# A change to a kernel

A Trainium2 kernel in raw Bass. Each change is traced through the code before it is run; then its result is given, and at the end why.

## The inputs

From the reference program:

~~~python
kernel_name = 'mk_flamingo_gated_d1_seqx_r8_b4b61e'
~~~

The reference program's inputs, by name, type and shape:

~~~text
x: float32 [16, 128, 128]
ctx_2048: float32 [16, 128, 256]
mask_BxS2_fk1: float32 [16, 128]
g_xattn: float32 [1]
g_ffn: float32 [1]
L0_xattn_W_src: float32 [256, 256]
L0_xattn_b_src: float32 [256]
L0_xattn_W_tgt: float32 [128, 128]
L0_xattn_b_tgt: float32 [128]
L0_xattn_W_out: float32 [128, 256]
L0_xattn_b_out: float32 [128]
L0_ffn_w1: float32 [8, 352, 128]
L0_ffn_w2: float32 [8, 128, 352]
L0_ffn_w3: float32 [8, 352, 128]
L0_ffn_new_w1: float32 [1, 352, 128]
L0_ffn_new_w2: float32 [1, 128, 352]
L0_ffn_new_w3: float32 [1, 352, 128]
L0_ffn_gate_weight: float32 [8, 128]
L0_ffn_new_gate_weight: float32 [1, 128]
L0_ffn_gate_bias: float32 [1]
~~~

## The kernel

This version passes the check below. Parts that the changes do not touch are left out, as marked.

~~~python
from contextlib import ExitStack
import concourse.bass as bass
from concourse import mybir
ALU = mybir.AluOpType
ACT = mybir.ActivationFunctionType
# ... lines 6 to 11 stand in the diff
FC = 2
H, HD = 8, 16
HP = 32
UN = 4
NG = NB // UN
GT = UN * P
NE, HID = 9, 352
# ... lines 19 to 25 stand in the diff
TOP_EPS = 1e-20
KNEE = 8.0
# ... lines 28 to 36 stand in the diff
        def ps(name, shape):
            return ctx.enter_context(nc.psum_tensor(name, shape, F32))
# ... lines 39 to 45 stand in the diff
        w_out, w_outg = sb("w_out", [P, 2, D]), sb("w_outg", [P, 2, D])
        b_key, b_qry = sb("b_key", [P, 1]), sb("b_qry", [P, 1])
# ... lines 48 to 54 stand in the diff
        xs = sb("xs", [P, NB, D])
# ... lines 56 to 62 stand in the diff
        vals = sb("vals", [P, NB, D])
        q_cur = sb("q_cur", [P, UN, P])
        v_cur = sb("v_cur", [P, UN, H, HP])
        mx = sb("mx", [P, 2, H])
        shifted, probs = sb("shifted", [P, 2, H, P]), sb("probs", [P, 2, H, P])
        probsT = sb("probsT", [P, 2, H, P])
        oT = sb("oT", [P, 2, 2, P])
        rden, upd, updT = sb("rden", [P, 2, H]), sb("upd", [P, 2, D]), sb("updT", [P, 2, P])
        st2, mv2, ve2, rs2 = sb("st2", [P, 2, 6]), sb("mv2", [P, 2, 2]), sb("ve2", [P, 2]), sb("rs2", [P, 2])
# ... lines 72 to 86 stand in the diff
        bank = [score_ps[:, i // 2, UN * (i % 2):UN * (i % 2) + UN, :] for i in range(4)]
        bank += [pt_ps[:, 0, :, :], pt_ps[:, 1, :, :]]
        bank = [b.rearrange("p a t -> p (a t)") for b in bank] + [ps_a[:, :], ps_b[:, :]]
# ... lines 90 to 96 stand in the diff
        stats1, var1, rstd1, ln1 = sem("stats1"), sem("var1"), sem("rstd1"), sem("ln1")
        xn1_turned, xn1_copied = sem("xn1_turned"), sem("xn1_copied")
        v_mm, k_mm, q_mm, r_mm = sem("v_mm"), sem("k_mm"), sem("q_mm"), sem("r_mm")
        v_done, k_done, q_done, r_done = sem("v_done"), sem("k_done"), sem("q_done"), sem("r_done")
        kh_pool, kh_dve, kh_act, res_done, bias_set = sem("kh_pool"), sem("kh_dve"), sem("kh_act"), sem("res_done"), sem("bias_set")
        cur_set, scores, maxed, shift, prob = sem("cur_set"), sem("scores"), sem("maxed"), sem("shift"), sem("prob")
        pt_a, pt_b, pt_copied, pv, o_copied = sem("pt_a"), sem("pt_b"), sem("pt_copied"), sem("pv"), sem("o_copied")
        o_turned, rdened, normed, u_turned, u_copied = (sem(n) for n in ("o_turned", "rdened", "normed", "u_turned", "u_copied"))
        o_mm, x2_done, x2_kept, var2, rstd2, ln2, l_turned, l_copied = (sem(n) for n in (
# ... lines 106 to 113 stand in the diff
                step(k, k)
            with eng.Fori(1, NG) as g:
                for r in range(UN):
                    step(g * UN + r, r)
            for k in range(NB, NB + 3):
                step(k, k % UN)
        def on(k, lag):
# ... lines 121 to 126 stand in the diff
            sp.dma_start(cst[:], consts).then_inc(ld_first, 16)
            sp.dma_start(w_src[:], w_srcT).then_inc(ld_first, 16)
            sp.dma_start(w_tgt[:], w_tgtT).then_inc(ld_first, 16)
            with sp.Fori(0, NG // 2) as i:
# ... lines 131 to 147 stand in the diff
            act.dma_start(mask_b[:], mask.partition_broadcast(P)).then_inc(ld_mask, 16)
            act.dma_start(b_key[:], b_src[0:D].rearrange("(p o) -> p o", o=1)).then_inc(ld_mask, 16)
            act.dma_start(b_qry[:], b_tgt.rearrange("(p o) -> p o", o=1)).then_inc(ld_mask, 16)
            act.dma_start(mask_t[:], maskT).then_inc(ld_mask, 16)
            act.dma_start(b_val[:], b_src[D:2 * D].partition_broadcast(P)).then_inc(ld_mask, 16)
# ... lines 153 to 155 left out
            for n in range(1, NG):
                act.dma_start(xs[:, n * UN:(n + 1) * UN, :], x[n * UN:(n + 1) * UN].rearrange("b t d -> t b d")).then_inc(ld_x[n], 16)
            act.dma_start(gate_w[:], gateT).then_inc(ld_gate, 16)
            act.dma_start(gate_bb[:], gate_b.partition_broadcast(P)).then_inc(ld_gate, 16)
# ... lines 160 to 165 left out
            with act.Fori(0, NG // 2) as i:
                for r in range(2):
# ... lines 168 to 170 left out
                    nc.scalar.copy(xn1T[:, r, :], ps_a[:, :]).then_inc(xn1_copied, 1)
                    act.wait_ge(k_done, j + 2)
                    for h in range(KH_DVE, H):
                        last = nc.scalar.activation(kheads[:, h, bass.ds(j * GT, GT)], kT[:, r, :], ACT.Copy,
                                                    scale=head_rows[:, h:h + 1])
                    last.then_inc(kh_act, 1)
            def step(k, r):
                if on(k, 1):
                    b, q = k - 1, (r - 1) % 2
                    if after(b, 2):
                        act.wait_ge(pv, b - 1)
                    act.wait_ge(pt_a, b + 1)
                    nc.scalar.copy(probsT[:, q, 0:UN, :], pt_ps[:, 0, :, :]).then_inc(pt_copied, 1)
                    act.wait_ge(pt_b, b + 1)
                    nc.scalar.copy(probsT[:, q, UN:H, :], pt_ps[:, 1, :, :]).then_inc(pt_copied, 1)
                if on(k, 3):
                    b = k - 3
                    act.wait_ge(l_turned, b + 1)
                    nc.scalar.copy(xn2T[:, bass.ds(b * P, P)], ps_a[:, 0:P]).then_inc(l_copied, 1)
                if on(k, 2):
                    b = k - 2
                    act.wait_ge(u_turned, b + 1)
                    if after(b, 2):
                        act.wait_ge(o_mm, b - 1)
                    nc.scalar.copy(updT[:, r % 2, :], ps_b[:, 0:P]).then_inc(u_copied, 1)
                if on(k, 1):
                    b = k - 1
                    act.wait_ge(pv, b + 1)
                    if after(b, 2):
                        act.wait_ge(o_turned, b - 1)
                    nc.scalar.copy(oT[:, (r - 1) % 2, :, :], ps_a[:, 0:2 * P].rearrange("p (a t) -> p a t", a=2)).then_inc(o_copied, 1)
                if on(k, 0):
                    act.wait_ge(shift, k + 1)
# ... lines 204 to 209 stand in the diff
                nc.scalar.copy(lgT[:, g * GT:(g + 1) * GT], bank[g][0:NE, :]).then_inc(lg_copied, 1)
            act.wait_ge(lg_biased, 2)
# ... lines 212 to 226 stand in the diff
            pool.wait_ge(scaled_w, 2)
            for j in range(NG):
                here = slice(j * UN, (j + 1) * UN)
                pool.wait_ge(var1, j + 1)
                nc.gpsimd.tensor_tensor(rs1[:, here], ve1[:, here], minus_half[:], ALU.pow).then_inc(rstd1, 1)
            with pool.Fori(0, NG // 2) as i:
                for r in range(2):
                    j = i * 2 + r
                    pool.wait_ge(k_done, j + 2)
                    for h in range(KH_POOL):
                        last = nc.gpsimd.tensor_tensor(kheads[:, h, bass.ds(j * GT, GT)], kT[:, r, :],
                                                       head_rows[:, h:h + 1].to_broadcast([P, GT]), ALU.mult)
                    last.then_inc(kh_pool, 1)
                    pool.wait_ge(r_done, j + 2)
                    here = xs[:, bass.ds(j * UN, UN), :]
                    nc.gpsimd.tensor_tensor(here, here, b_resg[:].unsqueeze(1).to_broadcast([P, UN, D]), ALU.add).then_inc(res_done, 1)
            def step(k, r):
                if on(k, 0):
                    if after(k, UN):
                        pool.wait_ge(pv, k - UN + 1)
                    nc.gpsimd.tensor_copy(q_cur[:, r, :], qT[:, bass.ds(k * P, P)])
                    nc.gpsimd.tensor_tensor(v_cur[:, r, :, 0:HD], vals[:, bass.ds(k, 1), :].rearrange("p o (h d) -> p (o h) d", h=H),
                                            mask_t[:, bass.ds(k, 1)].unsqueeze(1).to_broadcast([P, H, HD]), ALU.mult)
                    nc.gpsimd.tensor_copy(v_cur[:, r, :, HD:HD + 1], live_t[:, bass.ds(k, 1)].unsqueeze(1).to_broadcast([P, H, 1])).then_inc(cur_set, 1)
                if on(k, 3):
                    b, q = k - 3, (r - 3) % 2
                    pool.wait_ge(var2, b + 1)
                    nc.gpsimd.tensor_tensor(rs2[:, q:q + 1], ve2[:, q:q + 1], minus_half[:, 0:1], ALU.pow).then_inc(rstd2, 1)
            pool.wait_ge(v_done, NG + 1)
# ... lines 256 to 261 stand in the diff
            def link(ins):
                links[0] += 1
# ... lines 264 to 270 stand in the diff
                dve.wait_ge(ld_x[j], 16)
                for b in range(j * UN, (j + 1) * UN):
                    nc.vector.bn_stats(st1[:, b, :], xs[:, b, :]).then_inc(stats1, 1)
                dve.wait_ge(stats1, (j + 1) * UN)
                for b in range(j * UN, (j + 1) * UN):
                    last = nc.vector.bn_aggr(mv1[:, b, :], st1[:, b, :])
                link(last)
                here = slice(j * UN, (j + 1) * UN)
                nc.vector.tensor_scalar(ve1[:, here], mv1[:, here, 1], LN_EPS, None, ALU.add).then_inc(var1, 1)
            with dve.Fori(0, NG // 2) as i:
                for r in range(2):
# ... lines 282 to 284 left out
                    for b in range(UN):
                        last = nc.vector.tensor_scalar(xn1[:, r, b, :], xs[:, bass.ds(j * UN + b, 1), :].rearrange("p o d -> p (o d)"),
                                                       mv1[:, bass.ds(j * UN + b, 1), 0:1].rearrange("p o c -> p (o c)"), rs1[:, bass.ds(j * UN + b, 1)], ALU.subtract, ALU.mult)
                    last.then_inc(ln1, 1)
                    if r == 0:
                        dve.wait_ge(ld_mask, 5 * 16)
                    here, cols = bass.ds(j * UN, UN), bass.ds(j * GT, GT)
                    dve.wait_ge(v_mm, j + 1)
                    nc.vector.tensor_tensor(vals[:, here, :], bank[0].rearrange("p (b d) -> p b d", b=UN),
                                            b_val[:].unsqueeze(1).to_broadcast([P, UN, D]), ALU.add).then_inc(v_done, 1)
# ... lines 295 to 298 left out
                    nc.vector.scalar_tensor_tensor(kT[:, r, :], bank[1], b_key[:, 0:1], mask_b[:, cols], ALU.add, ALU.mult).then_inc(k_done, 1)
                    dve.wait_ge(k_done, j + 2)
                    for h in range(KH_POOL, KH_DVE):
                        last = nc.vector.tensor_scalar(kheads[:, h, bass.ds(j * GT, GT)], kT[:, r, :], head_rows[:, h:h + 1], None, ALU.mult)
                    last.then_inc(kh_dve, 1)
                    dve.wait_ge(q_mm, j + 1)
                    nc.vector.scalar_tensor_tensor(qT[:, cols], bank[2], b_qry[:, 0:1], mask_b[:, cols], ALU.add, ALU.mult).then_inc(q_done, 1)
# ... lines 306 to 311 stand in the diff
                    b, q = k - 2, r % 2
                    dve.wait_ge(o_turned, b + 1)
                    turned = ps_b[:, 0:2 * P].rearrange("p (h c) -> p h c", h=H)
                    nc.vector.reciprocal(rden[:, q, :], turned[:, :, HD]).then_inc(rdened, 1)
                    dve.wait_ge(rdened, b + 1)
                    if after(b, 2):
                        dve.wait_ge(u_turned, b - 1)
                    nc.vector.tensor_tensor(upd[:, q, :].rearrange("p (h d) -> p h d", h=H), turned[:, :, 0:HD],
                                            rden[:, q, :].unsqueeze(2).to_broadcast([P, H, HD]), ALU.mult).then_inc(normed, 1)
# ... lines 321 to 326 stand in the diff
                    q = r % 2
                    dve.wait_ge(scores, k + 1)
                    nc.vector.tensor_reduce(mx[:, q, :], score_ps[:, q, :, :], AX.X, ALU.max).then_inc(maxed, 1)
                    dve.wait_ge(maxed, k + 1)
                    if after(k, 2):
                        dve.wait_ge(prob, k - 1)
                    nc.vector.tensor_tensor(shifted[:, q, :, :], score_ps[:, q, :, :], mx[:, q, :].unsqueeze(2).to_broadcast([P, H, P]),
                                            ALU.subtract).then_inc(shift, 1)
                if on(k, 2):
                    b, q = k - 2, r % 2
                    here = xs[:, bass.ds(b, 1), :].rearrange("p o d -> p (o d)")
                    dve.wait_ge(o_mm, b + 1)
                    if after(b, 2):
                        dve.wait_ge(ln2, b - 1)
                    nc.vector.tensor_tensor(x2[:, q, :], ps_b[:, 2 * P:3 * P], here, ALU.add).then_inc(x2_done, 1)
                    dve.wait_ge(x2_done, b * 3 + 1)
                    nc.vector.bn_stats(st2[:, q, :], x2[:, q, :]).then_inc(x2_done, 1)
                    dve.wait_ge(x2_done, b * 3 + 2)
                    nc.vector.tensor_scalar(here, x2[:, q, :], 1.0, None, ALU.mult).then_inc(x2_kept, 1)
                    nc.vector.bn_aggr(mv2[:, q, :], st2[:, q, :]).then_inc(x2_done, 1)
                    dve.wait_ge(x2_done, b * 3 + 3)
                    nc.vector.tensor_scalar(ve2[:, q:q + 1], mv2[:, q, 1:2], LN_EPS, None, ALU.add).then_inc(var2, 1)
            dve.wait_ge(res_done, NG)
            turns(dve, step)
            dve.wait_ge(x2_kept, NB)
# ... lines 352 to 357 left out
            nc.vector.tensor_tensor(z[:], logits, gate_bb[:].unsqueeze(1).to_broadcast([P, NB, NE]), ALU.add).then_inc(lg_biased, 1)
            dve.wait_ge(lg_biased, 1)
            nc.vector.tensor_scalar(high3, z[:], KNEE, None, ALU.max).then_inc(lg_biased, 1)
# ... lines 361 to 367 left out
            link(nc.vector.tensor_tensor(key[:], key[:], high3, ALU.add))
            for choice in (one, two):
                link(nc.vector.tensor_reduce(best[:], key[:], AX.X, ALU.max))
                link(nc.vector.tensor_tensor(pick[:], key[:], wide(best), ALU.is_equal))
                link(nc.vector.tensor_tensor(pick[:], pick[:], low_first.unsqueeze(1).to_broadcast([P, NB, NE]), ALU.mult))
                link(nc.vector.tensor_reduce(first[:], pick[:], AX.X, ALU.max))
# ... lines 374 to 402 stand in the diff
            pe.wait_ge(scaled_w, 1)
            with pe.Fori(0, NG // 2) as i:
                for r in range(2):
                    j = i * 2 + r
                    pe.wait_ge(ld_ctx[r], i * 16 + 16)
                    pe.wait_ge(v_done, j + 1)
                    for b in range(UN):
                        for f in range(FC):
                            last = nc.tensor.matmul(bank[0][:, b * P:(b + 1) * P], ctx_r[:, r, f, b * P:(b + 1) * P], w_src[:, f, D:2 * D],
                                                    start=(f == 0), stop=(f == FC - 1))
                    last.then_inc(v_mm, 1)
                    pe.wait_ge(k_done, j + 1)
                    for f in range(FC):
                        last = nc.tensor.matmul(bank[1], w_src[:, f, 0:D], ctx_r[:, r, f, :], start=(f == 0), stop=(f == FC - 1))
                    last.then_inc(k_mm, 1)
                    pe.wait_ge(ln1, j + 1)
                    pe.wait_ge(xn1_copied, j + 1)
                    for b in range(UN):
                        last = nc.tensor.transpose(ps_a[:, b * P:(b + 1) * P], xn1[:, r, b, :], ident)
                    last.then_inc(xn1_turned, 1)
                    pe.wait_ge(xn1_copied, j + 2)
                    pe.wait_ge(q_done, j + 1)
                    nc.tensor.matmul(bank[2], w_tgt[:], xn1T[:, r, :], start=True, stop=True).then_inc(q_mm, 1)
                    pe.wait_ge(r_done, j + 1)
                    for b in range(UN):
                        last = nc.tensor.matmul(bank[3][:, b * P:(b + 1) * P], xn1T[:, r, b * P:(b + 1) * P], w_outg[:, 0, :], start=True, stop=True)
                    last.then_inc(r_mm, 1)
            def step(k, r):
                if on(k, 0):
# ... lines 432 to 435 left out
                    for half in range(2):
                        dst = score_ps[:, q, half * UN:(half + 1) * UN, :]
                        nc.tensor.matmul(dst, q_cur[:, r, :], kheads[:, half * UN:(half + 1) * UN, bass.ds(k * P, P)], start=True, stop=False)
                        last = nc.tensor.matmul(dst, share[:], bias_b[:, bass.ds(k * P, P)].unsqueeze(1).to_broadcast([P, UN, P]),
                                                start=False, stop=True)
                    last.then_inc(scores, 1)
                if on(k, 2):
# ... lines 443 to 446 left out
                    for a in range(2):
                        last = nc.tensor.transpose(ps_b[:, a * P:(a + 1) * P], oT[:, q, a, :], ident)
                    last.then_inc(o_turned, 1)
                if on(k, 1):
                    b, q = k - 1, (r - 1) % 2
                    pe.wait_ge(prob, b + 1)
                    for half, done in enumerate((pt_a, pt_b)):
                        if after(b, 1):
                            pe.wait_ge(pt_copied, b * 2 - 1 + half)
                        for h in range(UN):
                            last = nc.tensor.transpose(pt_ps[:, half, h, :], probs[:, q, half * UN + h, :], ident)
# ... lines 458 to 469 left out
                if on(k, 1):
                    b, q, place = k - 1, (r - 1) % 2, (r - 1) % UN
                    if after(b, 2):
                        pe.wait_ge(l_copied, b - 1)
                    for h in range(H):
                        pe.wait_ge(pt_copied, b * 2 + 1 + h // UN) if h % UN == 0 else None
                        row = HP * (h % UN)
                        last = nc.tensor.matmul(ps_a[row:row + HP, (h // UN) * P:(h // UN + 1) * P], v_cur[:, place, h, :], probsT[:, q, h, :],
                                                start=True, stop=True, tile_position=(0, row))
                    last.then_inc(pv, 1)
# ... lines 480 to 483 left out
            pe.wait_ge(kh_pool, NG + 2)
            pe.wait_ge(kh_dve, NG)
            pe.wait_ge(kh_act, NG + 2)
            pe.wait_ge(bias_set, 2)
            turns(pe, step)
            pe.wait_ge(ld_gate, 2 * 16)
            pe.wait_ge(l_copied, NB)
            for g in range(NG):
                nc.tensor.matmul(bank[g][0:NE, :], gate_w[:], xn2T[:, g * GT:(g + 1) * GT], start=True, stop=True).then_inc(lg_mm, 1)
            pe.wait_ge(lg_copied, NG)
# ... lines 494 to 517 stand in the diff
    import numpy as np
    import concourse.bacc as bacc
    from concourse.bass_utils import run_bass_kernel_spmd
    def split(a):
        return a.reshape(-1, P, a.shape[1]).transpose(1, 0, 2)
    ew1 = np.concatenate([L0_ffn_w1, L0_ffn_new_w1], axis=0)
    ew2 = np.concatenate([L0_ffn_w2, L0_ffn_new_w2], axis=0)
# ... lines 525 to 535 stand in the diff
        "mask": np.asarray(mask_BxS2_fk1).reshape(-1),
        "maskT": np.asarray(mask_BxS2_fk1).T,
        "g2": np.concatenate([g_xattn, g_ffn]),
        "consts": consts,
        "w_srcT": split(np.asarray(L0_xattn_W_src).T),
# ... lines 541 to 545 left out
        "w13T": np.stack([ew1.transpose(0, 2, 1), ew3.transpose(0, 2, 1)], axis=2),
        "w2T": w2_rows.reshape(NE, NC, P, D).transpose(0, 2, 1, 3),
        "gateT": np.concatenate([L0_ffn_gate_weight, L0_ffn_new_gate_weight], axis=0).T,
        "gate_b": np.concatenate([np.zeros(NE - 1, np.float32), L0_ffn_gate_bias]),
    }
    arrays = {"in_" + k: np.ascontiguousarray(v) for k, v in arrays.items()}
# ... lines 552 to 557 stand in the diff
~~~

## The check

Each version is built for the chip and then run in the instruction-level simulator with its race detector on. The run must end, and the outputs must be finite and agree with the reference within bounds. A version can fail by a data race, a semaphore race, a deadlock, NaN or inf, wrong values, a read of memory that it has not written, or a refusal by the build. The simulator fills memory that was never written with NaN and refuses most reads of bytes that still belong to an earlier tile. The race detector takes semaphore waits and drains, with what follows from them, as order. Queue order serves between TensorE's matmuls and transposes, except in the row-tile case below; on another engine it does not order a compute instruction's write after an earlier compute instruction's read, whatever the distance. It also counts as data races, when nothing orders them, two engines on one PSUM bank and 32-partition quadrant, reads included; two matmuls from different row tiles of one tiling mode into one bank and quadrant; and two Pool instructions in which different Q7 cores both read or both write the same 16 partitions, the cores being counted from each operand's start partition. A wait on an engine's compute instruction covers its earlier compute instructions. Most reads of SBUF or PSUM bytes last written under another tensor's name are refused, padding included.

## Change 1, to the kernel above

~~~diff
--- before.py
+++ after.py
@@ -6,6 +6,7 @@
 AX = mybir.AxisListType
 F32 = mybir.dt.float32
 BF16 = mybir.dt.bfloat16
+I32 = mybir.dt.int32
 P = 128
 NB = 16
 D = 128
@@ -19,7 +20,11 @@
 CH = [(0, 128), (128, 128), (256, 96)]
 NC = len(CH)
 KH_POOL, KH_DVE = 2, 5
-WR = 3
+NT = 2 * NB + NE - 1
+TR = 8
+RW = D + 4
+C_ID, C_WEIGHT = D, D + 1
+NOWHERE = 1 << 20
 SCALE = HD ** -0.5
 MASKED = -1.0e30
 LN_EPS = 1e-5
@@ -28,9 +33,10 @@
 FLOOR = -88.72
 STRETCH = 1024.0
 TAKEN = -1.0e6
-NCONST = P + H + NE
+CONSTS = {"ident": P, "head_rows": H, "low_first": NE, "tile_first": NB, "experts_below": NE * NE, "tiles": NT, "rows_below": P}
+NCONST = sum(CONSTS.values())
 def build(nc, x, ctxT, mask, maskT, g2, consts, w_srcT, b_src, w_tgtT, b_tgt, w_outT, b_out,
-          w13T, w2T, gateT, gate_b, out):
+          w13T, w2T, gateT, gate_b, x_rows, y_rows, out):
     with ExitStack() as ctx:
         def sb(name, shape, dt=F32):
             return ctx.enter_context(nc.sbuf_tensor(name, shape, dt))
@@ -39,7 +45,11 @@
         def sem(name):
             return ctx.enter_context(nc.semaphore(name))
         cst = sb("cst", [P, NCONST])
-        ident, head_rows, low_first = cst[:, 0:P], cst[:, P:P + H], cst[:, P + H:NCONST]
+        at, part = 0, {}
+        for name, width in CONSTS.items():
+            part[name] = cst[:, at:at + width]
+            at += width
+        ident, head_rows, low_first = part["ident"], part["head_rows"], part["low_first"]
         gates, tgates = sb("gates", [P, 2]), sb("tgates", [P, 2])
         w_src = sb("w_src", [P, FC, 2 * D])
         w_tgt = sb("w_tgt", [P, D])
@@ -48,7 +58,9 @@
         b_val = sb("b_val", [P, D])
         b_res, b_resg = sb("b_res", [P, D]), sb("b_resg", [P, D])
         mask_t, live_t = sb("mask_t", [P, NB]), sb("live_t", [P, NB])
-        mask_b = sb("mask_b", [P, NB * P])
+        stage = sb("stage", [P, 2, NB, RW])
+        room = stage[:].rearrange("p c b w -> p (c b w)")
+        mask_b = room[:, 0:NB * P]
         bias_b = sb("bias_b", [P, NB * P], BF16)
         share = sb("share", [P, P], BF16)
         minus_half = sb("minus_half", [P, UN])
@@ -56,7 +68,7 @@
         st1, mv1 = sb("st1", [P, NB, 6]), sb("mv1", [P, NB, 2])
         ve1, rs1 = sb("ve1", [P, NB]), sb("rs1", [P, NB])
         xn1, xn1T = sb("xn1", [P, 2, UN, D]), sb("xn1T", [P, 2, GT])
-        ctx_r = sb("ctx_r", [P, 2, FC, GT])
+        ctx_r = room[:, NB * P:NB * P + 2 * FC * GT].rearrange("p (r f t) -> p r f t", r=2, f=FC)
         kT = sb("kT", [P, 2, GT])
         qT = sb("qT", [P, NB * P])
         kheads = sb("kheads", [P, H, NB * P])
@@ -72,15 +84,28 @@
         x2, xn2 = sb("x2", [P, 2, D]), sb("xn2", [P, 2, D])
         xn2T = sb("xn2T", [P, NB * P])
         gate_w, gate_bb = sb("gate_w", [P, NE]), sb("gate_bb", [P, NE])
-        lgT = sb("lgT", [NE, NB * P])
+        lgT = qT[0:NE, :]
         z, sig, key, pick = (sb(n, [P, NB, NE]) for n in ("z", "sig", "key", "pick"))
         one, two, cw = (sb(n, [P, NB, NE]) for n in ("one", "two", "cw"))
+        both = sb("both", [P, NB, NE], BF16)
         high = sb("high", [P, NB * NE + 1])
         best, first, total = (sb(n, [P, NB]) for n in ("best", "first", "total"))
-        w13 = sb("w13", [P, WR, 2, HID])
-        w2 = sb("w2", [P, WR, NC, D])
-        gated = shifted[:].rearrange("p a h t -> p (a h t)")[:, 0:NC * GT].rearrange("p (c t) -> p c t", c=NC)
-        hidT = probs[:].rearrange("p a h t -> p (a h t)")[:, 0:NC * GT].rearrange("p (c t) -> p c t", c=NC)
+        rows_below, ones = sb("rows_below", [P, P], BF16), sb("ones", [P, P], BF16)
+        filled, below = sb("filled", [P, NE, NB]), sb("below", [P, NE, NE])
+        tiles_of, start, end, first_row = (sb(n, [P, NE]) for n in ("tiles_of", "start", "end", "first_row"))
+        slot_f, slot = sb("slot_f", [P, 2, NB]), sb("slot", [P, 2, NB], I32)
+        passed, expert_f = sb("passed", [1, NT, NE]), sb("expert_f", [1, NT])
+        expert_of = sb("expert_of", [1, NT], I32)
+        pad_row = sb("pad_row", [P, RW])
+        xg, xgT, ids, no_id = sb("xg", [P, TR, RW]), sb("xgT", [P, 2, P]), sb("ids", [P, TR], I32), sb("no_id", [P, 1], I32)
+        flat = [t[:].rearrange("p a h t -> p (a h t)") for t in (shifted, probs)] + [kheads[:].rearrange("p h t -> p (h t)")]
+        gated, hid = (flat[0][:, i * 2 * HID:(i + 1) * 2 * HID].rearrange("p (r h) -> p r h", r=2) for i in range(2))
+        hidT = flat[1][:, 0:2 * NC * P].rearrange("p (r c t) -> p r c t", r=2, c=NC)
+        yt = flat[1][:, 2 * NC * P:2 * NC * P + TR * D].rearrange("p (r d) -> p r d", r=TR)
+        n13, n2 = NE * 2 * HID, NE * NC * D
+        w13 = flat[2][:, 0:n13].rearrange("p (e a h) -> p e a h", e=NE, a=2)
+        w2 = flat[2][:, n13:n13 + n2].rearrange("p (e c d) -> p e c d", e=NE, c=NC)
+        ys = flat[2][:, n13 + n2:n13 + n2 + 2 * NB * D].rearrange("p (c b d) -> p c b d", c=2, b=NB)
         score_ps = ps("score_ps", [P, 2, H, P])
         pt_ps = ps("pt_ps", [P, 2, UN, P])
         ps_a, ps_b = ps("ps_a", [P, GT]), ps("ps_b", [P, GT])
@@ -90,7 +115,10 @@
         ld_first, ld_out, ld_mask, ld_gate = (sem(n) for n in ("ld_first", "ld_out", "ld_mask", "ld_gate"))
         ld_x = [sem(f"ld_x{n}") for n in range(NG)]
         ld_ctx = [sem(f"ld_ctx{n}") for n in range(2)]
-        ld_w = [sem(f"ld_w{n}") for n in range(WR)]
+        ld_w13, ld_w2, st_pad, st_rows = sem("ld_w13"), sem("ld_w2"), sem("st_pad"), sem("st_rows")
+        ld_tile = [sem(f"ld_tile{n}") for n in range(TR)]
+        st_y = [sem(f"st_y{n}") for n in range(TR)]
+        ld_y = [sem(f"ld_y{n}") for n in range(NG)]
         st_out = sem("st_out")
         dve_chain, act_chain, pool_set = sem("dve_chain"), sem("act_chain"), sem("pool_set")
         scaled_w = sem("scaled_w")
@@ -106,8 +134,13 @@
             "o_mm", "x2_done", "x2_kept", "var2", "rstd2", "ln2", "l_turned", "l_copied"))
         lg_mm, lg_copied, lg_turned, lg_biased, sig_exp = (sem(n) for n in (
             "lg_mm", "lg_copied", "lg_turned", "lg_biased", "sig_exp"))
-        h1_mm, h3_mm, silu_done, hid_done, y_mm, y_added = (sem(n) for n in (
-            "h1_mm", "h3_mm", "silu_done", "hid_done", "y_mm", "y_added"))
+        ids_copied = sem("ids_copied")
+        pad_set, staged, ids_set, chosen, ranked, slots_set, table_set = (sem(n) for n in (
+            "pad_set", "staged", "ids_set", "chosen", "ranked", "slots_set", "table_set"))
+        x_turned, x_copied, h1_mm, h3_mm, silu_done, hid_done = (sem(n) for n in (
+            "x_turned", "x_copied", "h1_mm", "h3_mm", "silu_done", "hid_done"))
+        ha_turned, hb_turned, ha_copied, hb_copied, y_mm, y_done, y_added = (sem(n) for n in (
+            "ha_turned", "hb_turned", "ha_copied", "hb_copied", "y_mm", "y_done", "y_added"))
         block = ctx.enter_context(nc.Block())
         def turns(eng, step):
             for k in range(UN):
@@ -121,6 +154,16 @@
             return not isinstance(k, int) or 0 <= k - lag < NB
         def after(b, n):
             return not isinstance(b, int) or b >= n
+        def tile_turns(eng, step):
+            for k in range(TR):
+                step(k, k, 0)
+            with eng.Fori(1, NT // TR) as i:
+                for r in range(TR):
+                    step(i * TR + r, r, i)
+            for k in range(NT, NT + 2):
+                step(k, k % TR, k // TR)
+        def has(k, lag):
+            return not isinstance(k, int) or 0 <= k - lag < NT
         @block.sync
         def _(sp):
             sp.dma_start(xs[:, 0:UN, :], x[0:UN].rearrange("b t d -> t b d")).then_inc(ld_x[0], 16)
@@ -131,17 +174,27 @@
                 for r in range(2):
                     sp.wait_ge(r_mm, i * 2 + r + 1)
                     sp.dma_start(ctx_r[:, r, :, :], ctxT[:, :, bass.ds((i * 2 + r) * GT, GT)]).then_inc(ld_ctx[r], 16)
-            for e in range(WR):
-                sp.dma_start(w13[:, e, :, :], w13T[e]).then_inc(ld_w[e], 16)
-                sp.dma_start(w2[:, e, :, :], w2T[e]).then_inc(ld_w[e], 16)
-            with sp.Fori(1, NE // WR) as i:
-                for e in range(WR):
-                    sp.wait_ge(y_mm, (i * WR + e - WR + 1) * NG + 1)
-                    sp.dma_start(w13[:, e, :, :], w13T[bass.ds(i * WR + e, 1)].rearrange("o p a b -> (o p) a b")).then_inc(ld_w[e], 16)
-                    sp.dma_start(w2[:, e, :, :], w2T[bass.ds(i * WR + e, 1)].rearrange("o p a b -> (o p) a b")).then_inc(ld_w[e], 16)
-            with sp.Fori(0, NG) as g:
-                sp.wait_ge(y_added, g + (NE - 1) * NG + 2)
-                sp.dma_start(out[bass.ds(g * UN, UN)].rearrange("b t d -> t b d"), xs[:, bass.ds(g * UN, UN), :]).then_inc(st_out, 16)
+            sp.wait_ge(pad_set, 2)
+            sp.dma_start(x_rows.rearrange("(n p) w -> p n w", p=P), pad_row[:].unsqueeze(1).to_broadcast([P, NT, RW])).then_inc(st_pad, 16)
+            sp.wait_ge(scores, NB)
+            sp.dma_start(w13, w13T.rearrange("e p a b -> p e a b")).then_inc(ld_w13, 16)
+            sp.dma_start(w2, w2T.rearrange("e p a b -> p e a b")).then_inc(ld_w2, 16)
+            sp.wait_ge(st_rows, 2 * NB * 16)
+            for r in range(TR):
+                sp.dma_start(xg[:, r, :], x_rows[r * P:(r + 1) * P]).then_inc(ld_tile[r], 16)
+            with sp.Fori(1, NT // TR) as i:
+                for r in range(TR):
+                    sp.wait_ge(st_y[r], i * 16)
+                    sp.dma_start(xg[:, r, :], x_rows[bass.ds((i * TR + r) * P, P)]).then_inc(ld_tile[r], 16)
+            for r in range(TR):
+                sp.wait_ge(st_y[r], (NT // TR) * 16)
+            y_tok = y_rows.rearrange("(c b t) d -> t c b d", c=2, t=P)
+            for g in range(NG):
+                for c in range(2):
+                    sp.dma_start(ys[:, c, g * UN:(g + 1) * UN, :], y_tok[:, c, g * UN:(g + 1) * UN, :]).then_inc(ld_y[g], 16)
+            for g in range(NG):
+                sp.wait_ge(y_added, 2 * g + 2)
+                sp.dma_start(out[g * UN:(g + 1) * UN].rearrange("b t d -> t b d"), xs[:, g * UN:(g + 1) * UN, :]).then_inc(st_out, 16)
             sp.wait_ge(st_out, 16 * NG)
         @block.scalar
         def _(act):
@@ -204,6 +257,11 @@
                     if after(k, 2):
                         act.wait_ge(pt_b, k - 1)
                     nc.scalar.activation(probs[:, r % 2, :, :], shifted[:, r % 2, :, :], ACT.Exp, scale=SCALE).then_inc(prob, 1)
+                if on(k, 3):
+                    b = k - 3
+                    act.wait_ge(ln2, b + 1)
+                    nc.scalar.copy(stage[:, :, bass.ds(b, 1), 0:D].rearrange("p c o d -> p (c o) d"),
+                                   xn2[:, (r - 3) % 2, :].unsqueeze(1).to_broadcast([P, 2, D])).then_inc(staged, 1)
             turns(act, step)
             for g in range(NG):
                 act.wait_ge(lg_mm, g + 1)
@@ -212,15 +270,35 @@
             nc.scalar.activation(sig[:], z[:], ACT.Exp, scale=-1.0).then_inc(sig_exp, 1)
             nc.scalar.activation(high[:], high[:], ACT.Exp, scale=-1.0).then_inc(sig_exp, 1)
             nc.scalar.preload_act_table(ACT.Silu)
-            with act.Fori(0, NE * NG) as u:
-                for c, (_, cn) in enumerate(CH):
-                    act.wait_ge(h1_mm, u * NC + c + 1)
-                    act.wait_ge(hid_done, u * NC + c + 1)
-                    nc.scalar.activation(gated[0:cn, c, :], bank[c][0:cn, :], ACT.Silu).then_inc(silu_done, 1)
+            act.wait_ge(table_set, 1)
+            def tile(k, r, i):
+                if has(k, 1):
+                    t, q = k - 1, (r - 1) % 2
+                    act.wait_ge(h1_mm, t + 1)
+                    if not isinstance(t, int) or t >= 2:
+                        act.wait_ge(hid_done, t - 1)
+                    nc.scalar.activation(gated[:, q, :], bank[q][:, 0:HID], ACT.Silu).then_inc(silu_done, 1)
+                if has(k, 2):
+                    t, q = k - 2, r % 2
+                    act.wait_ge(ha_turned, t + 1)
+                    if not isinstance(t, int) or t >= 2:
+                        act.wait_ge(y_mm, t - 1)
+                    nc.scalar.copy(hidT[:, q, 0:2, :], bank[4][:, 0:2 * P].rearrange("p (c t) -> p c t", c=2)).then_inc(ha_copied, 1)
+                if has(k, 0):
+                    act.wait_ge(x_turned, k + 1)
+                    if not isinstance(k, int) or k >= 2:
+                        act.wait_ge(h3_mm, k - 1)
+                    nc.scalar.copy(xgT[:, r % 2, :], bank[6][:, 0:P]).then_inc(x_copied, 1)
+            tile_turns(act, tile)
         @block.gpsimd
         def _(pool):
             nc.gpsimd.memset(minus_half[:], -0.5)
             nc.gpsimd.memset(share[:], 1.0 / P)
+            nc.gpsimd.memset(no_id[:], 0)
+            nc.gpsimd.memset(ones[:], 1.0)
+            nc.gpsimd.memset(pad_row[:], 0.0).then_inc(pad_set, 1)
+            pool.wait_ge(pad_set, 1)
+            nc.gpsimd.iota(pad_row[:, C_ID:C_ID + 1].bitcast(I32), pattern=[[0, 1]], base=NOWHERE, channel_multiplier=1).then_inc(pad_set, 1)
             nc.gpsimd.memset(v_cur[:], 0.0).then_inc(pool_set, 1)
             pool.wait_ge(pool_set, 1)
             pool.wait_ge(ld_first, 3 * 16)
@@ -256,6 +334,29 @@
             pool.wait_ge(q_done, NG + 1)
             pool.wait_ge(bias_set, 2)
             turns(pool, step)
+            pool.wait_ge(staged, NB)
+            nc.gpsimd.iota(stage[:, :, :, C_ID:C_ID + 1].bitcast(I32).rearrange("p c b o -> p (c b o)"), pattern=[[P, 2 * NB]], base=0, channel_multiplier=1).then_inc(ids_set, 1)
+            pool.wait_ge(ids_set, 1)
+            pool.wait_ge(st_pad, 16)
+            pool.wait_ge(slots_set, 2)
+            for c in range(2):
+                for b in range(NB):
+                    pool.indirect_dma_start(x_rows[:, :], bass.IndirectOffsetOnAxis(ap=slot[:, c, b:b + 1], axis=0), stage[:, c, b, :], None,
+                                            bounds_check=NT * P - 1, oob_is_err=False).then_inc(st_rows, 16)
+            last_row = pool.to_reg(2 * NB * P - 1)
+            def tile(k, r, i):
+                if has(k, 0):
+                    if has(k, 1):
+                        pool.wait_ge(ids_copied, k)
+                    pool.wait_ge(y_done, k + 1)
+                    nc.gpsimd.tensor_tensor(ids[:, r:r + 1], xg[:, r, C_ID:C_ID + 1].bitcast(I32), no_id[:], ALU.add).then_inc(ids_copied, 1)
+                if has(k, 1):
+                    place = (r - 1) % TR
+                    if isinstance(k, int) and k == NT:
+                        pool.wait_ge(ids_copied, NT)
+                    pool.indirect_dma_start(y_rows[:, :], bass.IndirectOffsetOnAxis(ap=ids[:, place:place + 1], axis=0), yt[:, place, :], None,
+                                            bounds_check=last_row, oob_is_err=False).then_inc(st_y[place], 16)
+            tile_turns(pool, tile)
         @block.vector
         def _(dve):
             links = [0]
@@ -264,7 +365,7 @@
                 ins.then_inc(dve_chain, 1)
                 dve.wait_ge(dve_chain, links[0])
             for s, places in ((v_done, 1), (k_done, 1), (q_done, 1), (r_done, 1), (xn1_copied, 1), (kh_pool, 2), (kh_act, 2),
-                              (y_mm, 1), (y_added, 1)):
+                              ):
                 dve.sem_inc(s, places)
             nc.vector.memset(high[:, NB * NE:NB * NE + 1], KNEE).then_inc(r_mm, 2)
             for j in range(NG):
@@ -306,6 +407,7 @@
                     dve.wait_ge(r_mm, j + 3)
                     nc.vector.tensor_tensor(xs[:, here, :], bank[3].rearrange("p (b d) -> p b d", b=UN), xs[:, here, :], ALU.add).then_inc(r_done, 1)
             nc.vector.tensor_scalar(bias_b[:], mask_b[:], 0.0, MASKED, ALU.is_equal, ALU.mult).then_inc(bias_set, 1)
+            nc.vector.tensor_copy(rows_below[:], part["rows_below"])
             nc.vector.tensor_scalar(live_t[:], mask_t[:], 0.0, None, ALU.not_equal).then_inc(bias_set, 1)
             def step(k, r):
                 if on(k, 2):
@@ -321,6 +423,8 @@
                 if on(k, 3):
                     b, q = k - 3, (r - 3) % 2
                     dve.wait_ge(rstd2, b + 1)
+                    if after(b, 2):
+                        dve.wait_ge(staged, b - 1)
                     nc.vector.tensor_scalar(xn2[:, q, :], x2[:, q, :], mv2[:, q, 0:1], rs2[:, q:q + 1],
                                             ALU.subtract, ALU.mult).then_inc(ln2, 1)
                 if on(k, 0):
@@ -374,29 +478,66 @@
                 link(nc.vector.tensor_tensor(choice[:], pick[:], wide(first), ALU.is_equal))
                 if choice is one:
                     link(nc.vector.scalar_tensor_tensor(key[:], one[:], TAKEN, key[:], ALU.mult, ALU.add))
-            link(nc.vector.tensor_tensor(one[:], one[:], two[:], ALU.add))
-            link(nc.vector.tensor_tensor(cw[:], one[:], sig[:], ALU.mult))
+            nc.vector.tensor_tensor(both[:], one[:], two[:], ALU.add).then_inc(chosen, 1)
+            dve.wait_ge(chosen, 1)
+            link(nc.vector.tensor_tensor(cw[:], both[:], sig[:], ALU.mult))
             link(nc.vector.tensor_reduce(total[:], cw[:], AX.X, ALU.add))
             link(nc.vector.tensor_scalar(total[:], total[:], TOP_EPS, None, ALU.add))
             link(nc.vector.reciprocal(total[:], total[:]))
             link(nc.vector.tensor_scalar(total[:], total[:], tgates[:, 1:2], None, ALU.mult))
             link(nc.vector.tensor_tensor(cw[:], cw[:], wide(total), ALU.mult))
-            link(nc.vector.memset(first[:], 0.0))
-            nc.vector.memset(best[:], 0.0).then_inc(hid_done, NC)
-            with dve.Fori(0, NE) as e:
-                with dve.Fori(0, NG) as g:
-                    for c, (_, cn) in enumerate(CH):
-                        n = e * (NG * NC) + g * NC + c
-                        dve.wait_ge(silu_done, n + 1)
-                        dve.wait_ge(h3_mm, n + 1)
-                        dve.wait_ge(y_mm, e * NG + g + 1)
-                        nc.vector.tensor_tensor(hidT[0:cn, c, :], gated[0:cn, c, :], bank[NC + c][0:cn, :], ALU.mult).then_inc(hid_done, 1)
-                    dve.wait_ge(y_mm, e * NG + g + 2)
-                    for b in range(UN):
-                        here = xs[:, bass.ds(g * UN + b, 1), :].rearrange("p o d -> p (o d)")
-                        weight = cw[:].rearrange("p b e -> p (b e)")[:, bass.ds(g * (UN * NE) + b * NE + e, 1)]
-                        last = nc.vector.scalar_tensor_tensor(here, bank[6][:, b * P:(b + 1) * P], weight, here, ALU.mult, ALU.add)
-                    last.then_inc(y_added, 1)
+            dve.wait_ge(staged, NB)
+            for c, choice in enumerate((one, two)):
+                link(nc.vector.tensor_tensor(pick[:], choice[:], cw[:], ALU.mult))
+                link(nc.vector.tensor_reduce(stage[:, c, :, C_WEIGHT], pick[:], AX.X, ALU.add))
+            dve.wait_ge(ranked, 2)
+            rank = bank[5][:, 0:NB * NE].rearrange("p (b e) -> p b e", b=NB)
+            link(nc.vector.tensor_tensor(filled[:], bank[6][:, 0:NE].unsqueeze(2).to_broadcast([P, NE, NB]),
+                                         part["tile_first"].unsqueeze(1).to_broadcast([P, NE, NB]), ALU.is_gt))
+            link(nc.vector.tensor_reduce(tiles_of[:], filled[:], AX.X, ALU.add))
+            link(nc.vector.tensor_tensor(below[:], part["experts_below"].rearrange("p (e f) -> p e f", e=NE),
+                                         tiles_of[:].unsqueeze(1).to_broadcast([P, NE, NE]), ALU.mult))
+            link(nc.vector.tensor_reduce(start[:], below[:], AX.X, ALU.add))
+            nc.vector.tensor_tensor(end[:], start[:], tiles_of[:], ALU.add)
+            link(nc.vector.tensor_scalar(first_row[:], start[:], float(P), None, ALU.mult))
+            link(nc.vector.tensor_tensor(key[:], rank, first_row[:].unsqueeze(1).to_broadcast([P, NB, NE]), ALU.add))
+            for c, choice in enumerate((one, two)):
+                link(nc.vector.tensor_tensor(pick[:], choice[:], key[:], ALU.mult))
+                link(nc.vector.tensor_reduce(slot_f[:, c, :], pick[:], AX.X, ALU.add))
+                nc.vector.tensor_copy(slot[:, c, :], slot_f[:, c, :]).then_inc(slots_set, 1)
+            link(nc.vector.tensor_tensor(passed[:], part["tiles"][0:1].unsqueeze(2).to_broadcast([1, NT, NE]),
+                                         end[0:1].unsqueeze(1).to_broadcast([1, NT, NE]), ALU.is_ge))
+            link(nc.vector.tensor_reduce(expert_f[:], passed[:], AX.X, ALU.add))
+            nc.vector.tensor_scalar(expert_of[:], expert_f[:], NE - 1.0, None, ALU.min).then_inc(table_set, 1)
+            def tile(k, r, i):
+                if has(k, 2):
+                    t, q = k - 2, r % 2
+                    dve.wait_ge(hb_turned, t + 1)
+                    if not isinstance(t, int) or t >= 2:
+                        dve.wait_ge(y_mm, t - 1)
+                    n = CH[2][1]
+                    nc.vector.tensor_copy(hidT[0:n, q, 2, :], bank[5][0:n, 0:P]).then_inc(hb_copied, 1)
+                if has(k, 1):
+                    t, q = k - 1, (r - 1) % 2
+                    dve.wait_ge(silu_done, t + 1)
+                    dve.wait_ge(h3_mm, t + 1)
+                    if not isinstance(t, int) or t >= 2:
+                        dve.wait_ge(hb_turned, t - 1)
+                    nc.vector.tensor_tensor(hid[:, q, :], gated[:, q, :], bank[2 + q][:, 0:HID], ALU.mult).then_inc(hid_done, 1)
+                if has(k, 2):
+                    t, place = k - 2, (r - 2) % TR
+                    turn = i if r >= 2 else i - 1
+                    dve.wait_ge(y_mm, t + 1)
+                    if not isinstance(k, int) or t >= TR:
+                        dve.wait_ge(st_y[place], turn * 16)
+                    nc.vector.tensor_scalar(yt[:, place, :], bank[7][:, 0:D], xg[:, place, C_WEIGHT:C_WEIGHT + 1], None, ALU.mult).then_inc(y_done, 1)
+            tile_turns(dve, tile)
+            for g in range(NG):
+                here = slice(g * UN, (g + 1) * UN)
+                dve.wait_ge(ld_y[g], 2 * 16)
+                for c in range(2):
+                    nc.vector.tensor_tensor(xs[:, here, :], xs[:, here, :], ys[:, c, here, :], ALU.add).then_inc(y_added, 1)
+                    dve.wait_ge(y_added, 2 * g + c + 1)
         @block.tensor
         def _(pe):
             pe.wait_ge(ld_first, 3 * 16)
@@ -494,24 +635,55 @@
             for b in range(NB):
                 last = nc.tensor.transpose(bank[4][:, b * NE:(b + 1) * NE], lgT[:, b * P:(b + 1) * P], ident[0:NE, 0:NE])
             last.then_inc(lg_turned, 1)
-            pe.wait_ge(lg_biased, 2)
-            with pe.Fori(0, NE // WR) as i:
-                for w in range(WR):
-                    with pe.Fori(0, NG) as g:
-                        pe.wait_ge(ld_w[w], i * 32 + 32)
-                        u = i * (WR * NG) + w * NG + g
-                        for c, (c0, cn) in enumerate(CH):
-                            pe.wait_ge(hid_done, u * NC + c + 1)
-                            moving = xn2T[:, bass.ds(g * GT, GT)]
-                            nc.tensor.matmul(bank[c][0:cn, :], w13[:, w, 0, c0:c0 + cn], moving, start=True, stop=True).then_inc(h1_mm, 1)
-                            nc.tensor.matmul(bank[NC + c][0:cn, :], w13[:, w, 1, c0:c0 + cn], moving, start=True, stop=True).then_inc(h3_mm, 1)
-                        pe.wait_ge(y_added, u + 1)
-                        for c, (_, cn) in enumerate(CH):
-                            pe.wait_ge(hid_done, u * NC + c + 1 + NC)
-                            for b in range(UN):
-                                last = nc.tensor.matmul(bank[6][:, b * P:(b + 1) * P], hidT[0:cn, c, b * P:(b + 1) * P], w2[0:cn, w, c, :],
-                                                        start=(c == 0 and b == 0), stop=(c == NC - 1 and b == UN - 1), skip_group_check=True)
-                        last.then_inc(y_mm, 1)
+            pe.wait_ge(chosen, 1)
+            sel = both[:].rearrange("p b e -> p (b e)")
+            nc.tensor.matmul(bank[5][:, 0:NB * NE], rows_below[:], sel, start=True, stop=False, skip_group_check=True)
+            for n in range(1, NB):
+                last = nc.tensor.matmul(bank[5][:, n * NE:NB * NE], ones[:], sel[:, 0:(NB - n) * NE], start=False, stop=(n == NB - 1), skip_group_check=True)
+            last.then_inc(ranked, 1)
+            for b in range(NB):
+                last = nc.tensor.matmul(bank[6][:, 0:NE], ones[:], both[:, b, :], start=(b == 0), stop=(b == NB - 1))
+            last.then_inc(ranked, 1)
+            pe.wait_ge(table_set, 1)
+            pe.wait_ge(ld_w13, 16)
+            pe.wait_ge(ld_w2, 16)
+            def tile(k, r, i):
+                if has(k, 1):
+                    t, q = k - 1, (r - 1) % 2
+                    e = pe.value_load(expert_of[0:1, bass.ds(t, 1)], min_val=0, max_val=NE - 1)
+                    pe.wait_ge(x_copied, t + 1)
+                    if not isinstance(t, int) or t >= 2:
+                        pe.wait_ge(hid_done, t - 1)
+                    nc.tensor.matmul(bank[q][:, 0:HID], xgT[:, q, :], w13[:, bass.ds(e, 1), 0, :].rearrange("p o h -> p (o h)"), start=True, stop=True).then_inc(h1_mm, 1)
+                if has(k, 2):
+                    t2, q2 = k - 2, r % 2
+                    pe.wait_ge(hid_done, t2 + 1)
+                    if not isinstance(t2, int) or t2 >= 1:
+                        pe.wait_ge(ha_copied, t2)
+                        pe.wait_ge(hb_copied, t2)
+                    for c in range(2):
+                        last = nc.tensor.transpose(bank[4][:, c * P:(c + 1) * P], hid[:, q2, c * P:(c + 1) * P], ident)
+                    last.then_inc(ha_turned, 1)
+                    c0, cn = CH[2]
+                    nc.tensor.transpose(bank[5][0:cn, 0:P], hid[:, q2, c0:c0 + cn], ident).then_inc(hb_turned, 1)
+                if has(k, 1):
+                    nc.tensor.matmul(bank[2 + q][:, 0:HID], xgT[:, q, :], w13[:, bass.ds(e, 1), 1, :].rearrange("p o h -> p (o h)"), start=True, stop=True).then_inc(h3_mm, 1)
+                if has(k, 0):
+                    pe.wait_ge(ld_tile[r], i * 16 + 16)
+                    if not isinstance(k, int) or k >= 1:
+                        pe.wait_ge(x_copied, k)
+                    nc.tensor.transpose(bank[6][:, 0:P], xg[:, r, 0:D], ident).then_inc(x_turned, 1)
+                if has(k, 2):
+                    e2 = pe.value_load(expert_of[0:1, bass.ds(t2, 1)], min_val=0, max_val=NE - 1)
+                    pe.wait_ge(ha_copied, t2 + 1)
+                    pe.wait_ge(hb_copied, t2 + 1)
+                    if not isinstance(t2, int) or t2 >= 1:
+                        pe.wait_ge(y_done, t2)
+                    for c, (_, cn) in enumerate(CH):
+                        last = nc.tensor.matmul(bank[7][:, 0:D], hidT[0:cn, q2, c, :], w2[0:cn, bass.ds(e2, 1), c, :].rearrange("p o d -> p (o d)"),
+                                                start=(c == 0), stop=(c == NC - 1))
+                    last.then_inc(y_mm, 1)
+            tile_turns(pe, tile)
 def kernel(x, ctx_2048, mask_BxS2_fk1, g_xattn, g_ffn, L0_xattn_W_src, L0_xattn_b_src, L0_xattn_W_tgt, L0_xattn_b_tgt,
            L0_xattn_W_out, L0_xattn_b_out, L0_ffn_w1, L0_ffn_w2, L0_ffn_w3, L0_ffn_new_w1, L0_ffn_new_w2, L0_ffn_new_w3,
            L0_ffn_gate_weight, L0_ffn_new_gate_weight, L0_ffn_gate_bias):
@@ -525,11 +697,16 @@
     ew3 = np.concatenate([L0_ffn_w3, L0_ffn_new_w3], axis=0)
     w2_rows = np.zeros((NE, NC * P, D), np.float32)
     w2_rows[:, :HID] = ew2.transpose(0, 2, 1)
-    consts = np.zeros((P, NCONST), np.float32)
-    consts[:, 0:P] = np.eye(P)
-    for p in range(P):
-        consts[p, P + p // HD] = 1.0
-    consts[:, P + H:] = np.arange(NE, 0, -1)
+    parts = {
+        "ident": np.eye(P),
+        "head_rows": np.arange(P)[:, None] // HD == np.arange(H),
+        "low_first": np.arange(NE, 0, -1),
+        "tile_first": np.arange(NB) * P,
+        "experts_below": (np.arange(NE)[None, :] < np.arange(NE)[:, None]).reshape(-1),
+        "tiles": np.arange(NT),
+        "rows_below": np.arange(P)[:, None] < np.arange(P)[None, :],
+    }
+    consts = np.concatenate([np.broadcast_to(parts[n], (P, w)) for n, w in CONSTS.items()], axis=1).astype(np.float32)
     arrays = {
         "x": x,
         "ctxT": split(np.asarray(ctx_2048).reshape(NB * P, FC * P).T),
@@ -552,6 +729,8 @@
     nc = bacc.Bacc("TRN2", target_bir_lowering=False, num_devices=1)
     args = [nc.dram_tensor(k, v.shape, mybir.dt.from_np(v.dtype), kind="ExternalInput").ap() for k, v in arrays.items()]
     out = nc.dram_tensor("out_0", (NB, P, D), F32, kind="ExternalOutput").ap()
-    build(nc, *args, out)
+    x_rows = nc.dram_tensor("x_rows", (NT * P, RW), F32).ap()
+    y_rows = nc.dram_tensor("y_rows", (2 * NB * P, D), F32).ap()
+    build(nc, *args, x_rows, y_rows, out)
     r = run_bass_kernel_spmd(nc, [arrays], core_ids=[0])
     return r.results[0]["out_0"]
~~~

### Trace

1. Hunks in order.
 - Constants: I32, NT = 2*16+9-1 = 40, TR = 8, RW = 132, C_ID = 128, C_WEIGHT = 129. `cst` widens to 410.
 - `stage` [P,2,16,132] now holds `mask_b` and `ctx_r` through `room`. `lgT` lies in `qT`.
 - New routing tensors. `gated`, `hid` lie in `shifted`; `hidT`, `yt` in `probs`; `w13`, `w2`, `ys` in `kheads`.
 - New semaphores, and `tile_turns`.
 - SP: pad fill of `x_rows`, weight loads, tile loads, `ys` loads, output.
 - ACT: copies xn2 to `stage`, then the tile pipeline on banks 0, 1, 4, 6.
 - Pool: memsets, iotas, scatters, ids.
 - DVE: the initial increments of y_mm, y_added and hid_done go; routing and the pipeline on banks 5, 2/3, 7 come in.
 - PE: rank matmuls in banks 5 and 6, then the tile pipeline.
 - Host: new consts and two DRAM scratch tensors.

2. Do the aliased views fit? `shifted` has 2048 floats, gated+hid use 1408. `probs` has 2048, 768+1024 = 1792 used. `kheads` has 16384, 6336+3456+4096 = 13888 used. `stage` has 2*16*132 = 4224; `room` gives 0..2047 to the mask and 2048..4095 to ctx, so floats 4096..4223 belong to neither. The printed SBUF tensors sum to about 48,000 floats, roughly 188 KiB, below the 208 KiB that the Trainium skill's SBUF page calls usable.

3. Does a stage write overtake a mask or ctx reader? ACT's first copy waits `ln2, b + 1`. The DVE issues that after the main loop, where it waited v_mm and k_mm, and after the `bias_b` read of mask_b. All old readers are covered. xn2 reuse: at b = 2 the DVE waits staged >= 1, the copy of b = 0, which is the right slot. That ACT copy sits at the end of step 3 and needs only DVE step 3's ln2, so no cycle forms.

4. Who writes each byte that the scatters read? The source is `stage[:, c, b, :]`, all 132 columns. ACT writes `0:D`, the iota writes column 128, the DVE writes column 129. Columns 130 and 131 get no write of their own. Row n = c*16+b starts at 132n. For n = 0, floats 130, 131 are old mask values, same tensor name. For n = 15 (1980), 2110 and 2111 are old ctx values. For n = 30 (3960), 4090 and 4091 are the last ctx-covered pair region, written. For n = 31 (4092), 4222 and 4223 lie beyond 4095. Can another line write them? `pad_row` is memset, `stage` is not; the left-out lines are unchanged and cannot name `stage`, and mask_b and ctx_r end at 4095. So the scatter for c = 1, b = 15 reads two floats per partition that nothing ever wrote. The skipped use downstream (only columns 0..129 of xg are computed on) does not remove the read, which the check counts.

5. Are the scatters otherwise ordered? Pool waits staged, ids_set, st_pad 16, slots_set 2; the latter follows the DVE weight writes. SP waits st_rows 2*16*16 = 512, the full total of 32 DMAs. `x_rows` is filled by the pad DMA in all 5120 rows. Pad ids are 1<<20 + p, beyond last_row, so they are dropped.

6. Routing arithmetic. rows_below[p,m] = p<m gives the count of earlier tokens in a block; the `ones` matmuls add earlier blocks to columns n*9 on. bank[6] holds totals. `filled` counts tiles up to 16, enough for 2048 tokens per expert. `start` sums f<e. A slot is rank + 128*start. For tile t the expert is the number of ends <= t, capped at 8. Needed tiles are at most 32+8 = 40 = NT. Counts are exact in fp32 PSUM, and the bf16 inputs are 0 or 1.

7. PSUM before reuse: bank 5 was last read by the pt copies, which PE waited for through pt_copied; bank 6 through l_copied. PE enters the tiles only after table_set, past the DVE reads of banks 4, 5, 6. The rank reads wait for `ranked, 2`. No collision shows.

8. Pipeline, k = 0: PE waits ld_tile[0] 16 and transposes to bank 6; ACT copies xgT[0]. k = 1: PE does h1 into bank 0 after x_copied 1, h3 into bank 2, and transposes tile 1 after x_copied 1. DVE forms hid[0]. k = 2: PE turns hid[0] after hid_done 1, ACT and DVE copy banks 4 and 5, y goes to bank 7, DVE writes yt[0]. Middle, k = 10 (i = 1, r = 2): DVE t = 8, place 0, turn 1, st_y[0] >= 16, tile 0's scatter done. k = 8 has turn 0, a wait on zero. Last, k = 41: t = 39, place 7, turn 4, 64. Each wait of PE, ACT and DVE is met by an earlier step or an earlier part of the same step; the cycle suspected between ha_copied and hid_done does not exist.

9. Pool at k waits y_done k+1, copies ids, then scatters tile k-1 after ids_copied k. Slot ids[r] is rewritten only after y_done k+1, behind the DVE's st_y wait. SP reloads xg[:, r] after st_y[r] i*16, behind every reader of that slot. The id add is all int32, which the Trainium skill's GPSIMD page calls exact. At k = 40, ids_copied 40 guards tile 39.

10. Tail: SP waits each st_y at 80, then loads `ys` from `y_rows`, whose 4096 rows each get one id p + 128*(16c+b). ld_y[g] reaches 32; y_added counts 2g+c+1 with its initial increment gone. Weight loads into `kheads` wait scores 16. `lgT` over `qT`: ACT writes after lg_mm, past all scores; Pool's copies into q_cur feed those scores, though PE's cur_set wait is in left-out lines.

11. Weighing: ordering, counts, routing and space hold on the printed lines. The finding is step 4: the last staging row's padding at floats 4222 and 4223 is unwritten and the scatter `stage[:, 1, 15, :]` reads it on every schedule. The forecast is a read of never-written memory at that DMA. The remaining doubt is whether copying two unused NaN floats by DMA is detected, or is reported as NaN on the way.

Verdict before the run: it reads memory that it has not written, or goes out of bounds (chance of passing: 30 in 100).

### Result

The version read memory that it had not written, or went out of bounds.

~~~text
RuntimeError: Attempt to read data for sbuf tensor stage (id: 20) accessed memory that's partially uninitialized
~~~

## Trying a fix

Step 4 found this: `stage` is the tensor the message names, and its unwritten part is floats 4222 and 4223, read by the scatter of `stage[:, 1, 15, :]`. `RW = D + 4` sets it off. A repair must leave no staged column unwritten; `RW = D + 2` does so for every row.

~~~diff
--- before.py
+++ after.py
@@ -23,5 +23,5 @@
 NT = 2 * NB + NE - 1
 TR = 8
-RW = D + 4
+RW = D + 2
 C_ID, C_WEIGHT = D, D + 1
 NOWHERE = 1 << 20
~~~

A row now ends at `C_WEIGHT`, so the copy, the iota and the weight reduction write all 130 columns. `stage` shrinks to 4160 floats, still above the 4096 that `mask_b` and `ctx_r` take through `room`. `pad_row`, `xg` and `x_rows` follow `RW`. Rows of 520 bytes stay aligned to 4 bytes. The remaining risk is a fault later in the tile pipeline, which the failed scatter kept from being reached. Chance of passing: 77 in 100.

The patched version passed the check.

The pass confirms that unwritten padding in the last staging row was what the check refused, and that no further fault that the check finds lay behind it in the scatters or the tile pipeline, whose remaining risk the forecast had named. The patched version was not run on a chip. The patch cures the read by removing the padding, and adds no order. It gives up rows of 132 floats for rows of 130. `pad_row`, memset whole, needs no mending.

## Why change 1 failed

The rule that decides is that a DMA's read of SBUF memory never written is refused, used afterwards or not. It comes from the check and the message. Before the change there was no `stage`, and `mask_b` and `ctx_r` were tensors of their own.

On a chip (not run), the two floats would only travel through `x_rows` into `xg`, whose consumers use `0:D`, `C_ID` and `C_WEIGHT`. By the code no output depends on them, so only the checker objects.

The trace in hindsight. Step 4 decided it, and its placing of the last row's padding recounts the same (31*132 + 130 = 4222). The result settles step 11's doubt: the read is refused as such, although its two floats are never used, and is not reported as NaN. The `cur_set` wait in step 10 rested on left-out lines. So did the DVE's `k_mm` wait that step 3 names, though the printed `dve.wait_ge(q_mm, j + 1)` covers the same TensorE reads of `ctx_r`.

To carry over. When a change packs several writers' fields into one padded row and moves whole rows by DMA, list the writer of every column, and check where earlier aliased writes end against the last row's padding.
